# A change to a kernel

A Trainium2 kernel in Tile for eight cores. Each change is traced through the code before it is run; then its result is given, and at the end why.

## The inputs

From the reference program:

~~~python
kernel_name = 'mk_seq_postln_d1_jaxref_r4_25c299'
_drawn_inputs = setup_float32
def setup_float32(seed: int=0):
    np.random.seed(seed)
    _w = jnp.asarray
    def _L0_attn_setup():
        import jax, jax.numpy as jnp
        import numpy as np
        EPS = 1.1920929e-07
        NUM_HEADS = 16
        SOFTCAP = 50.0
        def rms_norm(x):
            return x * jax.lax.rsqrt(jnp.mean(x * x, axis=-1, keepdims=True) + EPS)
        key = jax.random.key(0)
        ks = jax.random.split(key, 5)
        B, S, D = (2, 512, 256)
        x = jax.random.normal(ks[0], (B, S, D), dtype=jnp.float32)
        w_q = jax.random.normal(ks[1], (D, D), dtype=jnp.float32) * 0.02
        w_k = jax.random.normal(ks[2], (D, D), dtype=jnp.float32) * 0.02
        w_v = jax.random.normal(ks[3], (D, D), dtype=jnp.float32) * 0.02
        w_o = jax.random.normal(ks[4], (D, D), dtype=jnp.float32) * 0.02
        return {'x': x, 'w_q': w_q, 'w_k': w_k, 'w_v': w_v, 'w_o': w_o}
    _L0_attn_in = _L0_attn_setup()
    def _L0_ffn_setup():
        import jax, jax.numpy as jnp
        import numpy as np
        EMB = 256
        FF = 4 * EMB
        def _ternary(w):
            scale = jnp.maximum(jnp.mean(jnp.abs(w)), 1e-08)
            w_t = jnp.clip(jnp.round(w / scale), -1.0, 1.0)
            return w + jax.lax.stop_gradient(w_t - w)
        key = jax.random.key(0)
        kx, k1, k2, kb1, kb2 = jax.random.split(key, 5)
        x = jax.random.normal(kx, (4, 512, EMB), dtype=jnp.float32)
        lim1 = 1.0 / np.sqrt(EMB)
        lim2 = 1.0 / np.sqrt(FF)
        W1 = jax.random.uniform(k1, (FF, EMB), jnp.float32, -lim1, lim1)
        b1 = jax.random.uniform(kb1, (FF,), jnp.float32, -lim1, lim1)
        W2 = jax.random.uniform(k2, (EMB, FF), jnp.float32, -lim2, lim2)
        b2 = jax.random.uniform(kb2, (EMB,), jnp.float32, -lim2, lim2)
        return {'x': x, 'W1': W1, 'b1': b1, 'W2': W2, 'b2': b2}
    _L0_ffn_in = _L0_ffn_setup()
    _d = {'L0_attn_x': _L0_attn_in['x'], 'L0_attn_w_q': _L0_attn_in['w_q'], 'L0_attn_w_k': _L0_attn_in['w_k'], 'L0_attn_w_v': _L0_attn_in['w_v'], 'L0_attn_w_o': _L0_attn_in['w_o'], 'L0_ffn_W1': _L0_ffn_in['W1'], 'L0_ffn_b1': _L0_ffn_in['b1'], 'L0_ffn_W2': _L0_ffn_in['W2'], 'L0_ffn_b2': _L0_ffn_in['b2']}
    _x0 = _d['L0_attn_x']
    _d['L0_attn_x'] = jax.random.normal(jax.random.fold_in(jax.random.key(0), 1), (4, 1024, 256), dtype=_x0.dtype)
    del _x0
    return _d
def setup_float32(seed=0):
    import zlib
    import numpy as np
    out = dict(_drawn_inputs(seed))
    spreads = {}
    factors = {'L0_attn_w_q': 5.643,
     'L0_attn_w_k': 5.554,
     'L0_attn_w_v': 4.208,
     'L0_attn_w_o': 4.227,
     'L0_ffn_b1': 23.418,
     'L0_ffn_b2': 64.0}
    for name, (base, spread) in spreads.items():
        noise = np.random.default_rng([zlib.crc32(name.encode()), seed]).standard_normal(out[name].shape)
        drawn = base * np.exp(spread * noise) if base else spread * noise
        out[name] = jnp.asarray(drawn.astype(out[name].dtype))
    for name, factor in factors.items():
        out[name] = (out[name] * factor).astype(out[name].dtype)
    return out
def setup_inputs():
    return {k: jnp.asarray(v).astype(jnp.bfloat16) for k, v in setup_float32(0).items()}
~~~

## The kernel

This version passes the check below.

~~~python
import numpy as np
import ml_dtypes
import concourse.bass as bass
import concourse.tile as tile
from concourse import mybir
from concourse.libnrt import logical_to_physical_core_id, PhysicalAddress
from concourse.replica_groups import get_dma_mask_from_physical
BF = mybir.dt.bfloat16
F32 = mybir.dt.float32
F16 = mybir.dt.float16
ALU = mybir.AluOpType
ACT = mybir.ActivationFunctionType
AX = mybir.AxisListType
S = 1024
D = 256
NQ = 512
EPS_RMS = 1.1920929e-07
EPS_LN = 1e-5
CAP = 50.0
SHIFT = 4.0
FF = 1024
ORDER = (3, 2, 1, 0)
def input_shard_spec():
    return {"L0_attn_x": (("core_a", "core_b"), None, None)}
def _consts():
    p = np.arange(128)
    b16 = (p[:, None] // 16 == p[None, :] // 16) / 16.0
    sel = np.zeros((4, 128, 128))
    for j in range(4):
        for i in range(16):
            for e in range(2):
                sel[e, 32 * j + i, 32 * j + 16 * e + i] = 1
                sel[2 + e, 32 * j + 16 + i, 32 * j + 16 * e + i] = 1
    i = np.arange(32)
    seen = [np.concatenate([2 * i[None, :] + r >= (p % 64)[:, None]] + 2 * [64 + 2 * i[None, :] + r >= p[:, None]], axis=1)
            for r in range(2)]
    par = np.zeros((128, 2))
    par[:, 0] = (p // 16) % 2 == 0
    par[:, 1] = (p // 16) % 2 == 1
    b = np.concatenate([b16, *seen, sel[0], sel[1], sel[2], sel[3]], axis=1)
    return b.astype(ml_dtypes.bfloat16), par.astype(np.float32)
def _plan(t):
    full = []
    for c in range(t):
        for j in range(4):
            bank = []
            for i in range(4):
                e, kb = divmod(4 * c + i, 2 * t)
                bank.append((e, kb, 0, 128, 0, 128 * i, 0, 128))
            full.append((j, bank))
    diag = []
    for j in range(4):
        bank = [(e, 2 * t, 0, 128, 0, 64 * e, 64, 64) for e in range(2)]
        for u in range(2):
            at, q = 128 + 96 * u, 64 * u
            for e in range(2):
                bank.append((e, 2 * t + u, 0, 64, 64 * e, at, q, 32))
                bank.append((e, 2 * t + u, 0, 128, 0, at + 32 + 32 * e, q + 32, 32))
        diag.append((j, bank))
    size = 2 if t < 2 else 3
    groups = [(512, full[i:i + size]) for i in range(0, len(full), size)]
    return groups + [(320, diag[0:2]), (320, diag[2:4])]
def kernel(tc, ins, outs):
    nc = tc.nc
    x = ins["L0_attn_x"]
    out = outs[0]
    pid = nc.partition_id()
    par_r = pid % 2
    cb, cp = _consts()
    cb_d = nc.inline_tensor(cb, name="const_b")
    cp_d = nc.inline_tensor(cp, name="const_p")
    from contextlib import ExitStack
    with ExitStack() as ctx, tc.manual_schedule():
        cst = ctx.enter_context(tc.sbuf_pool(name="cst", bufs=1))
        big = ctx.enter_context(tc.sbuf_pool(name="big", bufs=1))
        wk = ctx.enter_context(tc.sbuf_pool(name="wk", bufs=2))
        ident_t = cst.tile([128, 128], BF, name="ident_t")
        warm = cst.tile([128, 512], BF, name="warm")
        eps_r = cst.tile([128, 1], F32, name="eps_r")
        shift = cst.tile([128, 1], F32, name="shift")
        mhalf = cst.tile([128, 1], F32, name="mhalf")
        junk = cst.tile([128, 1], F32, name="junk")
        nc.gpsimd.memset(eps_r[:], EPS_RMS)
        nc.vector.memset(warm[:], 0.0)
        nc.gpsimd.memset(ident_t[:], 1.0)
        nc.gpsimd.affine_select(out=ident_t[:], in_=ident_t[:], pattern=[[-1, 128]], compare_op=ALU.is_equal,
                                fill=0.0, base=0, channel_multiplier=1)
        ident = ident_t[:]
        c_b = cst.tile([128, 832], BF, name="c_b")
        c_p = cst.tile([128, 2], F32, name="c_p")
        b16 = c_b[:, 0:128]
        xb = big.tile([128, 8, D], BF, name="xb")
        xv = x[0].rearrange("(k p) d -> p k d", p=128)
        wq = big.tile([128, 2, D], BF, name="wq")
        wkk = big.tile([128, 2, D], BF, name="wkk")
        wv = big.tile([128, 2, D], BF, name="wv")
        wo = big.tile([128, 2, D], BF, name="wo")
        w1 = big.tile([128, 8, D], BF, name="w1")
        w2 = big.tile([128, 2, FF], BF, name="w2")
        xq = big.tile([128, 4, D], BF, name="xq")
        nc.sync.dma_start(out=xb[:, 0:4, :], in_=xv[:, 0:4, :])
        nc.scalar.dma_start(out=wkk[:], in_=ins["L0_attn_w_k"].rearrange("(t p) d -> p t d", p=128))
        nc.sync.dma_start(out=xb[:, 4:8, :], in_=xv[:, 4:8, :])
        nc.scalar.dma_start(out=wq[:], in_=ins["L0_attn_w_q"].rearrange("(t p) d -> p t d", p=128))
        nc.sync.dma_start(out=c_b[:], in_=cb_d[:])
        nc.sync.dma_start(out=c_p[:], in_=cp_d[:])
        nc.sync.dma_start(out=wv[:], in_=ins["L0_attn_w_v"].rearrange("(t p) d -> p t d", p=128))
        nc.sync.dma_start(out=xq[:].unsqueeze(2), in_=x[0].rearrange("(t p two) d -> p t two d", p=128, two=2)[:, :, bass.ds(par_r, 1), :])
        nc.sync.dma_start(out=wo[:], in_=ins["L0_attn_w_o"].rearrange("(t p) d -> p t d", p=128))
        nc.sync.dma_start(out=w1[:], in_=ins["L0_ffn_W1"].rearrange("(t p) d -> p t d", p=128))
        nc.sync.dma_start(out=w2[:], in_=ins["L0_ffn_W2"].rearrange("(t p) f -> p t f", p=128))
        nc.scalar.activation(out=junk[:], in_=eps_r[:], func=ACT.Abs_reciprocal_sqrt)
        b1 = cst.tile([128, FF], BF, name="b1")
        b2 = cst.tile([128, D], BF, name="b2")
        ones_f = cst.tile([128, 128], F32, name="ones_f")
        ones_r = cst.tile([128, 256], BF, name="ones_r")
        vaug = big.tile([128, 8, 16, 32], BF, name="vaug")
        vlow = big.tile([128, 8, 16, 32], BF, name="vlow")
        nc.gpsimd.memset(shift[:], -SHIFT)
        nc.gpsimd.memset(mhalf[:], -0.5)
        nc.gpsimd.memset(vaug[:, :, :, 16:32], 1.0)
        nc.gpsimd.memset(b1[:], 0.0)
        nc.gpsimd.memset(b2[:], 0.0)
        nc.gpsimd.memset(ones_f[:], 1.0)
        nc.gpsimd.memset(ones_r[:], 1.0)
        nc.sync.dma_start(out=b1[0:1, :], in_=ins["L0_ffn_b1"].rearrange("(o f) -> o f", o=1))
        nc.sync.dma_start(out=b2[0:1, :], in_=ins["L0_ffn_b2"].rearrange("(o f) -> o f", o=1))
        recv = [big.tile([128, 8, D], BF, name=f"recv{t}") for t in range(4)]
        nc.gpsimd.memset(vlow[:], 0.0)
        nc.gpsimd.memset(recv[0][:], 0.0)
        cc = ctx.enter_context(tc.collective(
            replica_groups=[list(range(8))], shared_outs=[r[:] for r in recv], sems=4))
        xT = big.tile([128, 2, S], BF, name="xT")
        wqT = big.tile([128, 2, D], BF, name="wqT")
        wkT = big.tile([128, 2, D], BF, name="wkT")
        wvT = big.tile([128, 2, D], BF, name="wvT")
        woT = big.tile([128, 2, D], BF, name="woT")
        kT = big.tile([128, 2, S], BF, name="kT")
        qx = [big.tile([128, 2, NQ], BF, name=f"qx{e}") for e in range(2)]
        msk = cst.tile([128, 96], BF, name="msk")
        with tc.psum_pool(name="pro", bufs=1) as pro, tc.sbuf_pool(name="prow", bufs=3) as prow:
            def bank(dt, cols, tag="bank", bufs=6):
                return pro.tile([128, cols], dt, name=tag, tag=tag, bufs=bufs)
            def transpose_w(w, wT, tag="bank", bufs=6):
                ps = bank(BF, 1024, tag, bufs)
                for t in range(2):
                    for kt in range(2):
                        nc.tensor.transpose(ps[:, kt * 256 + t * 128: kt * 256 + t * 128 + 128],
                                            w[:, t, kt * 128:(kt + 1) * 128], ident)
                nc.vector.tensor_copy(out=wT[:], in_=ps[:, 0:512].rearrange("p (k d) -> p k d", k=2))
            def transpose_x(half):
                ps = bank(BF, 1024)
                for kt in range(2):
                    for bk in range(4):
                        nc.tensor.transpose(ps[:, kt * 512 + bk * 128:kt * 512 + (bk + 1) * 128],
                                            xb[:, half * 4 + bk, kt * 128:(kt + 1) * 128], ident)
                nc.vector.tensor_copy(out=xT[:, 0, half * 512:(half + 1) * 512], in_=ps[:, 0:512])
                if half == 0:
                    nc.scalar.copy(out=xT[:, 1, half * 512:(half + 1) * 512], in_=ps[:, 512:1024])
                else:
                    nc.vector.tensor_copy(out=xT[:, 1, half * 512:(half + 1) * 512], in_=ps[:, 512:1024])
            wps = bank(F32, 512)
            for _ in range(7):
                nc.tensor.matmul(wps[:], warm[:, 0:128], warm[:], start=True, stop=True)
            transpose_w(wkk, wkT)
            transpose_x(0)
            xTq = xT[:].rearrange("p k (i two) -> p k i two", two=2)
            def project(u):
                kind, T, half = u["kind"], u["T"], u["half"]
                ps = u["ps"] = bank(F32, 512, u["tag"], u["bufs"])
                for kt in range(2):
                    if kind == "k":
                        rhs = xT[:, kt, half * 512:(half + 1) * 512]
                        w = wkT
                    else:
                        rhs = xTq[:, kt, :, bass.ds(par_r, 1)].rearrange("p i o -> p (i o)")
                        w = wqT
                    nc.tensor.matmul(ps[:], w[:, kt, T * 128:(T + 1) * 128], rhs, start=kt == 0, stop=kt == 1)
                sq = u["sq"] = prow.tile([128, 512], BF, name="sq")
                nc.scalar.activation(out=sq[:], in_=ps[:], func=ACT.Square)
            def norm(u):
                kind, T, half, ps = u["kind"], u["T"], u["half"], u["ps"]
                ms = bank(F32, 512, u["tag"], u["bufs"])
                nc.tensor.matmul(ms[:], b16, u["sq"][:], start=True, stop=True)
                rs = prow.tile([128, 512], F32, name="rs")
                nc.scalar.activation(out=rs[:], in_=ms[:], func=ACT.Abs_reciprocal_sqrt, bias=eps_r[:])
                if kind == "k":
                    nc.vector.tensor_tensor(out=kT[:, T, half * 512:(half + 1) * 512], in0=ps[:], in1=rs[:], op=ALU.mult)
                else:
                    for e in range(2):
                        nc.vector.scalar_tensor_tensor(out=qx[e][:, T, :], in0=ps[:], scalar=c_p[:, e:e + 1],
                                                       in1=rs[:], op0=ALU.mult, op1=ALU.mult)
            units = [dict(kind=k, T=T, half=h, tag="bank", bufs=6) for T in range(2) for k, h in (("k", 0), ("k", 1), ("q", 0))]
            units[-1].update(tag="late", bufs=2)
            project(units[0])
            transpose_x(1)
            transpose_w(wq, wqT)
            nc.vector.tensor_copy(
                out=msk[:].unsqueeze(1),
                in_=c_b[:, 128:320].rearrange("p (two i) -> p two i", two=2)[:, bass.ds(par_r, 1), :])
            for i in range(1, 6):
                project(units[i])
                norm(units[i - 1])
                if i == 4:
                    transpose_w(wv, wvT)
            norm(units[5])
        psum = ctx.enter_context(tc.psum_pool(name="ps", bufs=1, reuse_waits="tile"))
        nc.scalar.activation(out=junk[:], in_=eps_r[:], func=ACT.Tanh)
        w1T = big.tile([128, 2, FF], BF, name="w1T")
        w2T = big.tile([128, 8, D], BF, name="w2T")
        def values(kb2):
            ps = psum.tile([128, 512], F32, name="v", tag="m" if kb2 % 2 == 0 else "acc")
            for u in range(2):
                kb = kb2 * 2 + u
                for kt in range(2):
                    nc.tensor.matmul(ps[:, u * 256:(u + 1) * 256], xT[:, kt, kb * 128:(kb + 1) * 128],
                                     wvT[:, kt, :], start=kt == 0, stop=kt == 1)
            nc.vector.tensor_copy(out=vaug[:, kb2 * 2:kb2 * 2 + 2, :, 0:16],
                                  in_=ps[:].rearrange("p (u h i) -> p u h i", u=2, h=16))
        def wo_weights():
            ps = psum.tile([128, 1024], BF, name="m", tag="m")
            for t in range(2):
                for kt in range(2):
                    nc.tensor.transpose(ps[:, kt * 256 + t * 128: kt * 256 + t * 128 + 128],
                                        wo[:, t, kt * 128:(kt + 1) * 128], ident)
            nc.vector.tensor_copy(out=woT[:], in_=ps[:, 0:512].rearrange("p (k d) -> p k d", k=2))
        def ternary(w, nm):
            flat = w[:].rearrange("p a b -> p (a b)")
            sums = cst.tile([128, 4], F32, name=f"sum{nm}")
            tot = cst.tile([128, 1], F32, name=f"tot{nm}")
            thr = cst.tile([128, 3], F32, name=f"thr{nm}")
            tn = big.tile([128, 2048], BF, name=f"tn{nm}")
            def absolute(pc):
                nc.vector.tensor_reduce(out=sums[:, pc:pc + 1], in_=flat[:, pc * 512:(pc + 1) * 512], axis=AX.X, op=ALU.add,
                                        apply_absolute_value=True)
            def total():
                nc.vector.tensor_reduce(out=tot[:], in_=sums[:], axis=AX.X, op=ALU.add)
            def threshold():
                pt = psum.tile([128, 512], F32, name="m", tag="m")
                nc.tensor.matmul(pt[:, 0:1], ones_f[:], tot[:], start=True, stop=True)
                nc.vector.tensor_scalar(out=thr[:, 0:1], in0=pt[:, 0:1], scalar1=1.0 / (FF * D), scalar2=1e-8, op0=ALU.mult, op1=ALU.max)
                nc.vector.tensor_scalar(out=thr[:, 1:2], in0=thr[:, 0:1], scalar1=0.5, scalar2=None, op0=ALU.mult)
                nc.vector.tensor_scalar(out=thr[:, 2:3], in0=thr[:, 0:1], scalar1=-0.5, scalar2=None, op0=ALU.mult)
            def cut(pc):
                sl = slice(pc * 512, (pc + 1) * 512)
                neg = wk.tile([128, 512], BF, name="neg")
                nc.vector.tensor_scalar(out=neg[:], in0=flat[:, sl], scalar1=thr[:, 2:3], scalar2=None, op0=ALU.is_lt)
                nc.vector.scalar_tensor_tensor(out=tn[:, sl], in0=flat[:, sl], scalar=thr[:, 1:2], in1=neg[:],
                                               op0=ALU.is_gt, op1=ALU.subtract)
            return tn, [lambda: (absolute(0), absolute(1)), lambda: (absolute(2), absolute(3), total()), threshold,
                        lambda: (cut(0), cut(1)), lambda: (cut(2), cut(3))]
        def w1_transpose(t1, kt):
            t1v = t1[:].rearrange("p (t d) -> p t d", t=8)
            ps = psum.tile([128, 1024], BF, name="m", tag="m")
            for ft in range(8):
                nc.tensor.transpose(ps[:, ft * 128:(ft + 1) * 128], t1v[:, ft, kt * 128:(kt + 1) * 128], ident)
            nc.vector.tensor_copy(out=w1T[:, kt, :], in_=ps[:])
        def w2_transpose(t2, f4):
            t2v = t2[:].rearrange("p (t f) -> p t f", t=2)
            ps = psum.tile([128, 1024], BF, name="m", tag="m")
            for u in range(4):
                for ot in range(2):
                    nc.tensor.transpose(ps[:, u * 256 + ot * 128:u * 256 + ot * 128 + 128],
                                        t2v[:, ot, (f4 * 4 + u) * 128:(f4 * 4 + u + 1) * 128], ident)
            nc.vector.tensor_copy(out=w2T[:, f4 * 4:(f4 + 1) * 4, :], in_=ps[:].rearrange("p (u d) -> p u d", u=4))
        selv = c_b[:, 320:832].rearrange("p (s m) -> p s m", s=4)
        class Tile:
            pass
        def make_tile(t):
            c = Tile()
            c.t = t
            c.plan = _plan(t)
            c.acc = [None, None]
            c.evs = [None, None]
            c.total = sum(len(bank) for _, g in c.plan for _, bank in g)
            c.left = [c.total, c.total]
            c.seen = set()
            c.yT = wk.tile([128, 2, 128], BF, name="yT", bufs=4)
            c.zT = wk.tile([128, 2, 128], BF, name="zT", bufs=4)
            c.h = wk.tile([128, 8, 128], F32, name="h", bufs=3) if t else None
            c.hT = wk.tile([128, 8, 128], BF, name="hT", bufs=4)
            return c
        class Pair:
            pass
        def scores(pr):
            pr.sc = []
            for c, T, cols, grp in pr.items:
                sc = psum.tile([128, 3, 512], F32, name="sc", tag="sc", bufs=2)
                for i in range(len(grp[0][1])):
                    for b, (j, bank) in enumerate(grp):
                        e, kb, k0, kn, p0, col, q0, w = bank[i]
                        q0 += 128 * c.t
                        nc.tensor.matmul(sc[p0:p0 + kn, b, col:col + w],
                                         kT[32 * j:32 * j + 32, T, kb * 128 + k0:kb * 128 + k0 + kn],
                                         qx[e][32 * j:32 * j + 32, T, q0:q0 + w], start=True, stop=True)
                pr.sc.append(sc)
        def tanhs(pr):
            pr.th = wk.tile([128, 3072], F16, name="th", bufs=3)
            at = 0
            pr.spans = []
            for (c, T, cols, grp), sc in zip(pr.items, pr.sc):
                n = cols * len(grp)
                nc.scalar.activation(out=pr.th[:, at:at + n].rearrange("p (b w) -> p b w", w=cols),
                                     in_=sc[:, 0:len(grp), 0:cols], func=ACT.Tanh, scale=1.0 / (4.0 * CAP))
                pr.spans.append(at)
                at += n
            pr.size = at
        def exps(pr):
            pr.pt = wk.tile([128, 3072], BF, name="pt", bufs=3)
            nc.scalar.activation(out=pr.pt[:, 0:pr.size], in_=pr.th[:, 0:pr.size], func=ACT.Exp, scale=CAP, bias=shift[:])
        def masks(pr):
            for (c, T, cols, grp), at in zip(pr.items, pr.spans):
                if cols == 320:
                    view = pr.pt[:, at:at + cols * len(grp)].rearrange("p (b w) -> p b w", w=cols)
                    v = view[:, :, 128:320].rearrange("p b (u w) -> p b u w", u=2)
                    nc.vector.tensor_tensor(out=v, in0=v, op=ALU.mult,
                                            in1=msk[:].unsqueeze(1).unsqueeze(1).to_broadcast([128, len(grp), 2, 96]))
        def pv(pr):
            for (c, T, cols, grp), at in zip(pr.items, pr.spans):
                view = pr.pt[:, at:at + cols * len(grp)].rearrange("p (b w) -> p b w", w=cols)
                if c.acc[T] is None:
                    c.acc[T] = psum.tile([128, 2, 256], F32, name="acc", tag="acc")
                acc = c.acc[T]
                for i in range(len(grp[0][1])):
                    for b, (j, bank) in enumerate(grp):
                        e, kb, k0, kn, p0, col, q0, w = bank[i]
                        h = 8 * T + 2 * j + e
                        c.left[T] -= 1
                        first = (T, j) not in c.seen
                        c.seen.add((T, j))
                        val = vlow if kn == 64 else vaug
                        nc.tensor.matmul(acc[32 * j:32 * j + 32, e, q0:q0 + w], val[:, kb, h, :],
                                         view[:, b, col:col + w], start=first, stop=c.left[T] < 4,
                                         skip_group_check=True)
                if c.left[T] == 0:
                    ev = c.evs[T] = wk.tile([128, 2, 128], BF, name="ev", bufs=2)
                    nc.vector.tensor_copy(out=ev[:], in_=acc[:, :, 0:128])
                    tasks.append((normalize, c, T))
                    if T == 1:
                        tasks.append((attn_out, c))
                        tasks.append((normed_rows, c))
                        if c.t:
                            tasks.append((hidden, c, 0))
                            tasks.append((hidden, c, 4))
        def normalize(c, T):
            ev = c.evs[T]
            yl = psum.tile([128, 2, 128], F32, name="m", tag="m")
            for k in (1, 0):
                for e in range(2):
                    nc.tensor.matmul(yl[:, k, :], selv[:, 2 * k + e, :], ev[:, e, :], start=e == 0, stop=e == 1)
            rl = wk.tile([128, 128], F32, name="rl")
            nc.vector.reciprocal(out=rl[:], in_=yl[:, 1, :])
            nc.vector.tensor_tensor(out=c.yT[:, T, :], in0=yl[:, 0, :], in1=rl[:], op=ALU.mult)
        def statistics(src):
            st = wk.tile([128, 6], F32, name="st", bufs=4)
            mv = wk.tile([128, 2], F32, name="mv", bufs=4)
            ve = wk.tile([128, 1], F32, name="ve", bufs=4)
            rstd = wk.tile([128, 1], F32, name="rstd", bufs=4)
            nc.vector.bn_stats(out=st[:], in_=src)
            nc.vector.bn_aggr(out=mv[:], in_=st[:])
            nc.gpsimd.tensor_scalar(out=ve[:], in0=mv[:, 1:2], scalar1=EPS_LN, scalar2=None, op0=ALU.add)
            nc.gpsimd.tensor_tensor(out=rstd[:], in0=ve[:], in1=mhalf[:], op=ALU.pow)
            return mv, rstd
        def attn_out(c):
            wops = psum.tile([128, 512], F32, name="m", tag="m")
            for J in range(2):
                nc.tensor.matmul(wops[:, 0:256], c.yT[:, J, :], woT[:, J, :], start=J == 0, stop=J == 1)
            c.r = wk.tile([128, 256], F32, name="r", bufs=3)
            nc.vector.tensor_tensor(out=c.r[:], in0=wops[:, 0:256], in1=xq[:, c.t, :], op=ALU.add)
            c.st = statistics(c.r[:])
        def normed_rows(c):
            mv, rstd = c.st
            zb = wk.tile([128, 256], BF, name="zb", bufs=3)
            nc.vector.tensor_scalar(out=zb[:], in0=c.r[:], scalar1=mv[:, 0:1], scalar2=rstd[:], op0=ALU.subtract, op1=ALU.mult)
            tp = psum.tile([128, 1024], BF, name="m", tag="m")
            for kt in range(2):
                nc.tensor.transpose(tp[:, kt * 128:(kt + 1) * 128], zb[:, kt * 128:(kt + 1) * 128], ident)
            c.z = wk.tile([128, 256], F32, name="z", bufs=4)
            nc.vector.tensor_scalar(out=c.z[:], in0=c.r[:], scalar1=mv[:, 0:1], scalar2=rstd[:], op0=ALU.subtract, op1=ALU.mult)
            nc.vector.tensor_copy(out=c.zT[:], in_=tp[:, 0:256].rearrange("p (k q) -> p k q", k=2))
        def up(hp, c, f):
            for u in range(4):
                ft = f + u
                nc.tensor.matmul(hp[:, u, :], b1[:, ft * 128:(ft + 1) * 128], ones_r[:, 0:128], start=True, stop=False)
                for kt in range(2):
                    nc.tensor.matmul(hp[:, u, :], w1T[:, kt, ft * 128:(ft + 1) * 128], c.zT[:, kt, :], start=False, stop=kt == 1)
        def hidden(c, f):
            hp = psum.tile([128, 4, 128], F32, name="m", tag="m")
            up(hp, c, f)
            nc.vector.tensor_copy(out=c.h[:, f:f + 4, :], in_=hp[:])
        def down(fp, c, f):
            if f == 0:
                nc.tensor.matmul(fp, ones_r[:, 0:128], b2[:], start=True, stop=False)
            for ft in range(f, f + 4):
                nc.tensor.matmul(fp, c.hT[:, ft, :], w2T[:, ft, :], start=False, stop=ft == 7)
        def residual(fp, c):
            c.r2 = wk.tile([128, 256], F32, name="r2", bufs=3)
            nc.vector.tensor_tensor(out=c.r2[:], in0=fp, in1=c.z[:], op=ALU.add)
            c.st2 = statistics(c.r2[:])
        def result(c):
            mv, rstd = c.st2
            c.ob = big.tile([128, D], BF, name=f"ob{c.t}")
            nc.vector.tensor_scalar(out=c.ob[:], in0=c.r2[:], scalar1=mv[:, 0:1], scalar2=rstd[:], op0=ALU.subtract, op1=ALU.mult)
        def store(tl):
            ov = out[:, 256 * tl:256 * (tl + 1), :].rearrange("b (p two) d -> p b (two d)", two=2)
            nc.sync.dma_start(out=ov, in_=recv[tl][:].rearrange("p (b two) d -> p b (two d)", two=2))
        def ship(c):
            slot = c.t
            inc = cc.remote_dma_broadcast_einops(recv[slot][:], c.ob[:], remote_sem=cc.sems[slot], repeat="R p f -> S p R f")
            cc.wait_inc(cc.sems[slot], inc, acquire=[recv[slot][:]])
            store(slot)
        def ship_root(c):
            slot = c.t
            for arm in tc.SwitchCoreId([mybir.EngineType.Pool], n=256):
                rank = arm.logical % 8
                root = logical_to_physical_core_id(arm.logical - rank, arm.node_id_4, trn_type="TRN2")
                pa = PhysicalAddress.from_phys(root, node_id=arm.node_id_4)
                mask = get_dma_mask_from_physical(int(arm) % 128, root)
                use = [e for e in range(16) if mask >> e & 1][:8]
                cc.remote_dma(recv[slot][:, rank, :], c.ob[:], remote_sem=cc.sems[slot], pid=pa.pnc,
                              routing_id=pa.rid, dma_engine_mask=sum(1 << e for e in use))
                if rank == 0:
                    cc.wait_inc(cc.sems[slot], 64, acquire=[recv[slot][:]])
        t1, tasks1 = ternary(w1, "1")
        t2, tasks2 = ternary(w2, "2")
        tasks = [(wo_weights,)] + [(f,) for f in tasks1] + [(w1_transpose, t1, 0), (w1_transpose, t1, 1)] \
            + [(f,) for f in tasks2] + [(w2_transpose, t2, 0), (w2_transpose, t2, 1)]
        def run(n=1):
            for _ in range(n):
                if tasks:
                    f, *a = tasks.pop(0)
                    f(*a)
        tiles = [make_tile(t) for t in ORDER]
        pairs = []
        for c in tiles:
            mine = [(c, T, cols, grp) for T in range(2) for cols, grp in c.plan]
            for i in range(0, len(mine), 2):
                pr = Pair()
                pr.items = mine[i:i + 2]
                pairs.append(pr)
        scores(pairs[0])
        tanhs(pairs[0])
        values(0)
        values(1)
        scores(pairs[1])
        values(2)
        values(3)
        for e in range(2):
            nc.gpsimd.tensor_copy(out=vlow[64 * e:64 * e + 64].rearrange("p k (h e) i -> p k h e i", e=2)[:, :, :, e, :],
                                  in_=vaug[0:64].rearrange("p k (h e) i -> p k h e i", e=2)[:, :, :, e, :])
        last = len(pairs) - 1
        for i, pr in enumerate(pairs):
            if i < last:
                tanhs(pairs[i + 1])
            exps(pr)
            if i + 2 <= last:
                scores(pairs[i + 2])
            if i < last:
                run()
            masks(pr)
            pv(pr)
            if i < last:
                run()
        c3, c2, c1, c0 = tiles
        while tasks and tasks[0][1] is not c0:
            run()
        for c in (c3, c2, c1):
            nc.scalar.activation(out=c.hT[:], in_=c.h[:], func=ACT.Gelu)
        fps = psum.tile([128, 3, 512], F32, name="sc", tag="sc", bufs=2)
        hps = psum.tile([128, 3, 512], F32, name="sc", tag="sc", bufs=2)
        fp = [hps[:, 2, 0:256]] + [fps[:, k, 0:256] for k in range(3)]
        while tasks and tasks[0][0] is not attn_out:
            run()
        run()
        down(fp[3], c3, 0)
        down(fp[3], c3, 4)
        run()
        assert not tasks
        residual(fp[3], c3)
        down(fp[2], c2, 0)
        for f in (0, 4):
            hp = hps[:, f // 4, :].rearrange("p (u q) -> p u q", u=4)
            up(hp, c0, f)
            nc.scalar.activation(out=c0.hT[:, f:f + 4, :], in_=hp, func=ACT.Gelu)
        result(c3)
        ship(c3)
        down(fp[2], c2, 4)
        residual(fp[2], c2)
        down(fp[1], c1, 0)
        down(fp[0], c0, 0)
        down(fp[0], c0, 4)
        down(fp[1], c1, 4)
        result(c2)
        ship(c2)
        residual(fp[0], c0)
        residual(fp[1], c1)
        result(c0)
        result(c1)
        ship(c1)
        ship_root(c0)
        store(0)
~~~

## The check

Each version is built for the chip and then run in the instruction-level simulator with its race detector on. The run must end, and the outputs must be finite and agree with the reference within bounds. A version can fail by a data race, a semaphore race, a deadlock, NaN or inf, wrong values, a read of memory that it has not written, or a refusal by the build. The simulator fills memory that was never written with NaN and refuses most reads of bytes that still belong to an earlier tile. Tile gives a tile its slot at its first write; tiles of one tag take their slots in the order in which the code first writes them, while other ready work may be reordered; a deadlock over slots is found when the kernel is built.

## Change 1, to the kernel above

~~~diff
--- before.py
+++ after.py
@@ -19,7 +19,7 @@
 CAP = 50.0
 SHIFT = 4.0
 FF = 1024
-ORDER = (3, 2, 1, 0)
+ORDER = (0, 1, 2, 3)
 def input_shard_spec():
     return {"L0_attn_x": (("core_a", "core_b"), None, None)}
 def _consts():
@@ -46,16 +46,17 @@
             bank = []
             for i in range(4):
                 e, kb = divmod(4 * c + i, 2 * t)
-                bank.append((e, kb, 0, 128, 0, 128 * i, 0, 128))
+                bank.append((e, kb, 128 * i, 0, 128, False))
             full.append((j, bank))
     diag = []
     for j in range(4):
-        bank = [(e, 2 * t, 0, 128, 0, 64 * e, 64, 64) for e in range(2)]
+        bank = [(e, 2 * t, 64 * e, 64, 64, False) for e in range(2)]
         for u in range(2):
             at, q = 128 + 96 * u, 64 * u
             for e in range(2):
-                bank.append((e, 2 * t + u, 0, 64, 64 * e, at, q, 32))
-                bank.append((e, 2 * t + u, 0, 128, 0, at + 32 + 32 * e, q + 32, 32))
+                bank.append((e, 2 * t + u, at, q, 32, True))
+            for e in range(2):
+                bank.append((e, 2 * t + u, at + 32 + 32 * e, q + 32, 32, False))
         diag.append((j, bank))
     size = 2 if t < 2 else 3
     groups = [(512, full[i:i + size]) for i in range(0, len(full), size)]
@@ -111,6 +112,8 @@
         nc.sync.dma_start(out=w2[:], in_=ins["L0_ffn_W2"].rearrange("(t p) f -> p t f", p=128))
         nc.scalar.activation(out=junk[:], in_=eps_r[:], func=ACT.Abs_reciprocal_sqrt)
         b1 = cst.tile([128, FF], BF, name="b1")
+        b1c = cst.tile([8, 128], BF, name="b1c")
+        b1T = cst.tile([128, 8], F32, name="b1T")
         b2 = cst.tile([128, D], BF, name="b2")
         ones_f = cst.tile([128, 128], F32, name="ones_f")
         ones_r = cst.tile([128, 256], BF, name="ones_r")
@@ -119,15 +122,15 @@
         nc.gpsimd.memset(shift[:], -SHIFT)
         nc.gpsimd.memset(mhalf[:], -0.5)
         nc.gpsimd.memset(vaug[:, :, :, 16:32], 1.0)
-        nc.gpsimd.memset(b1[:], 0.0)
-        nc.gpsimd.memset(b2[:], 0.0)
-        nc.gpsimd.memset(ones_f[:], 1.0)
-        nc.gpsimd.memset(ones_r[:], 1.0)
+        nc.gpsimd.memset(vlow[:], 0.0)
+        nc.vector.memset(ones_f[:], 1.0)
+        nc.vector.memset(ones_r[:], 1.0)
+        nc.vector.memset(b1[:], 0.0)
         nc.sync.dma_start(out=b1[0:1, :], in_=ins["L0_ffn_b1"].rearrange("(o f) -> o f", o=1))
-        nc.sync.dma_start(out=b2[0:1, :], in_=ins["L0_ffn_b2"].rearrange("(o f) -> o f", o=1))
+        nc.sync.dma_start(out=b1c[:], in_=ins["L0_ffn_b1"].rearrange("(t p) -> t p", p=128))
+        nc.sync.dma_start(out=b2[:], in_=ins["L0_ffn_b2"].rearrange("(o f) -> o f", o=1).to_broadcast([128, D]))
         recv = [big.tile([128, 8, D], BF, name=f"recv{t}") for t in range(4)]
-        nc.gpsimd.memset(vlow[:], 0.0)
-        nc.gpsimd.memset(recv[0][:], 0.0)
+        nc.gpsimd.memset(recv[ORDER[-1]][:], 0.0)
         cc = ctx.enter_context(tc.collective(
             replica_groups=[list(range(8))], shared_outs=[r[:] for r in recv], sems=4))
         xT = big.tile([128, 2, S], BF, name="xT")
@@ -136,7 +139,9 @@
         wvT = big.tile([128, 2, D], BF, name="wvT")
         woT = big.tile([128, 2, D], BF, name="woT")
         kT = big.tile([128, 2, S], BF, name="kT")
+        qf = big.tile([128, 2, NQ], BF, name="qf")
         qx = [big.tile([128, 2, NQ], BF, name=f"qx{e}") for e in range(2)]
+        kz = big.tile([128, 2, 8, 128], BF, name="kz")
         msk = cst.tile([128, 96], BF, name="msk")
         with tc.psum_pool(name="pro", bufs=1) as pro, tc.sbuf_pool(name="prow", bufs=3) as prow:
             def bank(dt, cols, tag="bank", bufs=6):
@@ -166,50 +171,61 @@
             transpose_x(0)
             xTq = xT[:].rearrange("p k (i two) -> p k i two", two=2)
             def project(u):
-                kind, T, half = u["kind"], u["T"], u["half"]
+                kind, T, half, n = u["kind"], u["T"], u["half"], u["n"]
                 ps = u["ps"] = bank(F32, 512, u["tag"], u["bufs"])
                 for kt in range(2):
                     if kind == "k":
                         rhs = xT[:, kt, half * 512:(half + 1) * 512]
                         w = wkT
                     else:
-                        rhs = xTq[:, kt, :, bass.ds(par_r, 1)].rearrange("p i o -> p (i o)")
+                        rhs = xTq[:, kt, half * 256:(half + 1) * 256, bass.ds(par_r, 1)].rearrange("p i o -> p (i o)")
                         w = wqT
-                    nc.tensor.matmul(ps[:], w[:, kt, T * 128:(T + 1) * 128], rhs, start=kt == 0, stop=kt == 1)
+                    nc.tensor.matmul(ps[:, 0:n], w[:, kt, T * 128:(T + 1) * 128], rhs, start=kt == 0, stop=kt == 1)
                 sq = u["sq"] = prow.tile([128, 512], BF, name="sq")
-                nc.scalar.activation(out=sq[:], in_=ps[:], func=ACT.Square)
+                nc.scalar.activation(out=sq[:, 0:n], in_=ps[:, 0:n], func=ACT.Square)
             def norm(u):
-                kind, T, half, ps = u["kind"], u["T"], u["half"], u["ps"]
+                kind, T, half, n, ps = u["kind"], u["T"], u["half"], u["n"], u["ps"]
                 ms = bank(F32, 512, u["tag"], u["bufs"])
-                nc.tensor.matmul(ms[:], b16, u["sq"][:], start=True, stop=True)
+                nc.tensor.matmul(ms[:, 0:n], b16, u["sq"][:, 0:n], start=True, stop=True)
                 rs = prow.tile([128, 512], F32, name="rs")
-                nc.scalar.activation(out=rs[:], in_=ms[:], func=ACT.Abs_reciprocal_sqrt, bias=eps_r[:])
+                nc.scalar.activation(out=rs[:, 0:n], in_=ms[:, 0:n], func=ACT.Abs_reciprocal_sqrt, bias=eps_r[:])
+                dst = kT if kind == "k" else qf
+                dst = dst[:, T, half * n:(half + 1) * n]
+                nc.vector.tensor_tensor(out=dst, in0=ps[:, 0:n], in1=rs[:, 0:n], op=ALU.mult)
                 if kind == "k":
-                    nc.vector.tensor_tensor(out=kT[:, T, half * 512:(half + 1) * 512], in0=ps[:], in1=rs[:], op=ALU.mult)
+                    eng = nc.vector if (T, half) == (0, 0) else nc.gpsimd
+                    low = dst.rearrange("p (k c) -> p k c", c=128)[:, :, 0:64]
+                    for e in range(2):
+                        eng.tensor_scalar(out=kz[:, T, 4 * half:4 * half + 4, 64 * e:64 * e + 64], in0=low,
+                                          scalar1=c_p[:, e:e + 1], scalar2=None, op0=ALU.mult)
                 else:
                     for e in range(2):
-                        nc.vector.scalar_tensor_tensor(out=qx[e][:, T, :], in0=ps[:], scalar=c_p[:, e:e + 1],
-                                                       in1=rs[:], op0=ALU.mult, op1=ALU.mult)
-            units = [dict(kind=k, T=T, half=h, tag="bank", bufs=6) for T in range(2) for k, h in (("k", 0), ("k", 1), ("q", 0))]
-            units[-1].update(tag="late", bufs=2)
+                        nc.vector.tensor_scalar(out=qx[e][:, T, half * n:(half + 1) * n], in0=dst,
+                                                scalar1=c_p[:, e:e + 1], scalar2=None, op0=ALU.mult)
+            units = [dict(kind=k, T=T, half=h, n=n, tag="bank", bufs=6)
+                     for h in range(2) for T in range(2) for k, n in (("k", 512), ("q", 256))]
+            for u in units[-1:]:
+                u.update(tag="late", bufs=2)
             project(units[0])
+            transpose_w(wq, wqT)
             transpose_x(1)
-            transpose_w(wq, wqT)
+            project(units[1])
+            norm(units[0])
             nc.vector.tensor_copy(
                 out=msk[:].unsqueeze(1),
                 in_=c_b[:, 128:320].rearrange("p (two i) -> p two i", two=2)[:, bass.ds(par_r, 1), :])
-            for i in range(1, 6):
+            for i in range(2, len(units)):
                 project(units[i])
                 norm(units[i - 1])
                 if i == 4:
                     transpose_w(wv, wvT)
-            norm(units[5])
+            norm(units[-1])
         psum = ctx.enter_context(tc.psum_pool(name="ps", bufs=1, reuse_waits="tile"))
         nc.scalar.activation(out=junk[:], in_=eps_r[:], func=ACT.Tanh)
         w1T = big.tile([128, 2, FF], BF, name="w1T")
         w2T = big.tile([128, 8, D], BF, name="w2T")
         def values(kb2):
-            ps = psum.tile([128, 512], F32, name="v", tag="m" if kb2 % 2 == 0 else "acc")
+            ps = psum.tile([128, 512], F32, name="v", tag="m")
             for u in range(2):
                 kb = kb2 * 2 + u
                 for kt in range(2):
@@ -217,13 +233,19 @@
                                      wvT[:, kt, :], start=kt == 0, stop=kt == 1)
             nc.vector.tensor_copy(out=vaug[:, kb2 * 2:kb2 * 2 + 2, :, 0:16],
                                   in_=ps[:].rearrange("p (u h i) -> p u h i", u=2, h=16))
+            for e in range(2):
+                nc.gpsimd.tensor_copy(
+                    out=vlow[64 * e:64 * e + 64, 2 * kb2:2 * kb2 + 2].rearrange("p k (h e) i -> p k h e i", e=2)[:, :, :, e, :],
+                    in_=vaug[0:64, 2 * kb2:2 * kb2 + 2].rearrange("p k (h e) i -> p k h e i", e=2)[:, :, :, e, :])
         def wo_weights():
             ps = psum.tile([128, 1024], BF, name="m", tag="m")
             for t in range(2):
                 for kt in range(2):
                     nc.tensor.transpose(ps[:, kt * 256 + t * 128: kt * 256 + t * 128 + 128],
                                         wo[:, t, kt * 128:(kt + 1) * 128], ident)
+            nc.tensor.transpose(ps[:, 512:520], b1c[:], ident[0:8, 0:8])
             nc.vector.tensor_copy(out=woT[:], in_=ps[:, 0:512].rearrange("p (k d) -> p k d", k=2))
+            nc.vector.tensor_copy(out=b1T[:], in_=ps[:, 512:520])
         def ternary(w, nm):
             flat = w[:].rearrange("p a b -> p (a b)")
             sums = cst.tile([128, 4], F32, name=f"sum{nm}")
@@ -277,7 +299,7 @@
             c.seen = set()
             c.yT = wk.tile([128, 2, 128], BF, name="yT", bufs=4)
             c.zT = wk.tile([128, 2, 128], BF, name="zT", bufs=4)
-            c.h = wk.tile([128, 8, 128], F32, name="h", bufs=3) if t else None
+            c.h = wk.tile([128, 8, 128], F32, name="h", bufs=3) if t != ORDER[-1] else None
             c.hT = wk.tile([128, 8, 128], BF, name="hT", bufs=4)
             return c
         class Pair:
@@ -288,11 +310,13 @@
                 sc = psum.tile([128, 3, 512], F32, name="sc", tag="sc", bufs=2)
                 for i in range(len(grp[0][1])):
                     for b, (j, bank) in enumerate(grp):
-                        e, kb, k0, kn, p0, col, q0, w = bank[i]
+                        e, kb, col, q0, w, shared = bank[i]
                         q0 += 128 * c.t
-                        nc.tensor.matmul(sc[p0:p0 + kn, b, col:col + w],
-                                         kT[32 * j:32 * j + 32, T, kb * 128 + k0:kb * 128 + k0 + kn],
-                                         qx[e][32 * j:32 * j + 32, T, q0:q0 + w], start=True, stop=True)
+                        if shared and e:
+                            continue
+                        keys = kz[32 * j:32 * j + 32, T, kb, :] if shared else kT[32 * j:32 * j + 32, T, kb * 128:(kb + 1) * 128]
+                        rhs = qf if shared else qx[e]
+                        nc.tensor.matmul(sc[:, b, col:col + w], keys, rhs[32 * j:32 * j + 32, T, q0:q0 + w], start=True, stop=True)
                 pr.sc.append(sc)
         def tanhs(pr):
             pr.th = wk.tile([128, 3072], F16, name="th", bufs=3)
@@ -323,25 +347,25 @@
                 acc = c.acc[T]
                 for i in range(len(grp[0][1])):
                     for b, (j, bank) in enumerate(grp):
-                        e, kb, k0, kn, p0, col, q0, w = bank[i]
+                        e, kb, col, q0, w, shared = bank[i]
                         h = 8 * T + 2 * j + e
                         c.left[T] -= 1
                         first = (T, j) not in c.seen
                         c.seen.add((T, j))
-                        val = vlow if kn == 64 else vaug
+                        val = vlow if shared else vaug
                         nc.tensor.matmul(acc[32 * j:32 * j + 32, e, q0:q0 + w], val[:, kb, h, :],
                                          view[:, b, col:col + w], start=first, stop=c.left[T] < 4,
                                          skip_group_check=True)
                 if c.left[T] == 0:
-                    ev = c.evs[T] = wk.tile([128, 2, 128], BF, name="ev", bufs=2)
+                    ev = c.evs[T] = wk.tile([128, 2, 128], BF, name="ev", bufs=3)
                     nc.vector.tensor_copy(out=ev[:], in_=acc[:, :, 0:128])
                     tasks.append((normalize, c, T))
                     if T == 1:
                         tasks.append((attn_out, c))
                         tasks.append((normed_rows, c))
-                        if c.t:
-                            tasks.append((hidden, c, 0))
-                            tasks.append((hidden, c, 4))
+                        if c.h is not None:
+                            later.append((hidden, c, 0))
+                            later.append((hidden, c, 4))
         def normalize(c, T):
             ev = c.evs[T]
             yl = psum.tile([128, 2, 128], F32, name="m", tag="m")
@@ -378,21 +402,24 @@
             c.z = wk.tile([128, 256], F32, name="z", bufs=4)
             nc.vector.tensor_scalar(out=c.z[:], in0=c.r[:], scalar1=mv[:, 0:1], scalar2=rstd[:], op0=ALU.subtract, op1=ALU.mult)
             nc.vector.tensor_copy(out=c.zT[:], in_=tp[:, 0:256].rearrange("p (k q) -> p k q", k=2))
-        def up(hp, c, f):
+            nc.gpsimd.tensor_tensor(out=c.z[:], in0=c.z[:], in1=b2[:], op=ALU.add)
+        def bias(hp, f):
             for u in range(4):
-                ft = f + u
-                nc.tensor.matmul(hp[:, u, :], b1[:, ft * 128:(ft + 1) * 128], ones_r[:, 0:128], start=True, stop=False)
+                nc.tensor.matmul(hp[:, u, :], b1[:, (f + u) * 128:(f + u + 1) * 128], ones_r[:, 0:128], start=u == 0, stop=False,
+                                 skip_group_check=True)
+        def up(hp, c, f, biased=False):
+            for u in range(4):
                 for kt in range(2):
-                    nc.tensor.matmul(hp[:, u, :], w1T[:, kt, ft * 128:(ft + 1) * 128], c.zT[:, kt, :], start=False, stop=kt == 1)
+                    nc.tensor.matmul(hp[:, u, :], w1T[:, kt, (f + u) * 128:(f + u + 1) * 128], c.zT[:, kt, :],
+                                     start=kt == 0 and not biased, stop=kt == 1, skip_group_check=biased)
         def hidden(c, f):
             hp = psum.tile([128, 4, 128], F32, name="m", tag="m")
             up(hp, c, f)
-            nc.vector.tensor_copy(out=c.h[:, f:f + 4, :], in_=hp[:])
+            nc.vector.tensor_tensor(out=c.h[:, f:f + 4, :], in0=hp[:], in1=b1T[:, f:f + 4].unsqueeze(2).to_broadcast([128, 4, 128]),
+                                    op=ALU.add)
         def down(fp, c, f):
-            if f == 0:
-                nc.tensor.matmul(fp, ones_r[:, 0:128], b2[:], start=True, stop=False)
             for ft in range(f, f + 4):
-                nc.tensor.matmul(fp, c.hT[:, ft, :], w2T[:, ft, :], start=False, stop=ft == 7)
+                nc.tensor.matmul(fp, c.hT[:, ft, :], w2T[:, ft, :], start=ft == 0, stop=ft == 7)
         def residual(fp, c):
             c.r2 = wk.tile([128, 256], F32, name="r2", bufs=3)
             nc.vector.tensor_tensor(out=c.r2[:], in0=fp, in1=c.z[:], op=ALU.add)
@@ -423,13 +450,15 @@
                     cc.wait_inc(cc.sems[slot], 64, acquire=[recv[slot][:]])
         t1, tasks1 = ternary(w1, "1")
         t2, tasks2 = ternary(w2, "2")
-        tasks = [(wo_weights,)] + [(f,) for f in tasks1] + [(w1_transpose, t1, 0), (w1_transpose, t1, 1)] \
+        tasks = [(values, 1), (values, 2), (values, 3), (wo_weights,)]
+        later = [(f,) for f in tasks1] + [(w1_transpose, t1, 0), (w1_transpose, t1, 1)] \
             + [(f,) for f in tasks2] + [(w2_transpose, t2, 0), (w2_transpose, t2, 1)]
-        def run(n=1):
-            for _ in range(n):
-                if tasks:
-                    f, *a = tasks.pop(0)
+        def run(*queues):
+            for q in queues:
+                if q:
+                    f, *a = q.pop(0)
                     f(*a)
+                    return
         tiles = [make_tile(t) for t in ORDER]
         pairs = []
         for c in tiles:
@@ -440,14 +469,8 @@
                 pairs.append(pr)
         scores(pairs[0])
         tanhs(pairs[0])
+        scores(pairs[1])
         values(0)
-        values(1)
-        scores(pairs[1])
-        values(2)
-        values(3)
-        for e in range(2):
-            nc.gpsimd.tensor_copy(out=vlow[64 * e:64 * e + 64].rearrange("p k (h e) i -> p k h e i", e=2)[:, :, :, e, :],
-                                  in_=vaug[0:64].rearrange("p k (h e) i -> p k h e i", e=2)[:, :, :, e, :])
         last = len(pairs) - 1
         for i, pr in enumerate(pairs):
             if i < last:
@@ -456,46 +479,48 @@
             if i + 2 <= last:
                 scores(pairs[i + 2])
             if i < last:
-                run()
+                run(tasks, later)
             masks(pr)
             pv(pr)
             if i < last:
-                run()
-        c3, c2, c1, c0 = tiles
-        while tasks and tasks[0][1] is not c0:
-            run()
-        for c in (c3, c2, c1):
+                run(later, tasks)
+        ca, cb, cd, cz = tiles
+        while later:
+            run(later)
+        for c in (ca, cb, cd):
             nc.scalar.activation(out=c.hT[:], in_=c.h[:], func=ACT.Gelu)
         fps = psum.tile([128, 3, 512], F32, name="sc", tag="sc", bufs=2)
         hps = psum.tile([128, 3, 512], F32, name="sc", tag="sc", bufs=2)
         fp = [hps[:, 2, 0:256]] + [fps[:, k, 0:256] for k in range(3)]
-        while tasks and tasks[0][0] is not attn_out:
-            run()
-        run()
-        down(fp[3], c3, 0)
-        down(fp[3], c3, 4)
-        run()
+        hp = [hps[:, k, :].rearrange("p (u q) -> p u q", u=4) for k in range(2)]
+        for f in range(2):
+            bias(hp[f], 4 * f)
+        while tasks[0][0] is not attn_out:
+            run(tasks)
+        run(tasks)
+        down(fp[1], ca, 0)
+        down(fp[1], ca, 4)
+        run(tasks)
         assert not tasks
-        residual(fp[3], c3)
-        down(fp[2], c2, 0)
-        for f in (0, 4):
-            hp = hps[:, f // 4, :].rearrange("p (u q) -> p u q", u=4)
-            up(hp, c0, f)
-            nc.scalar.activation(out=c0.hT[:, f:f + 4, :], in_=hp, func=ACT.Gelu)
-        result(c3)
-        ship(c3)
-        down(fp[2], c2, 4)
-        residual(fp[2], c2)
-        down(fp[1], c1, 0)
-        down(fp[0], c0, 0)
-        down(fp[0], c0, 4)
-        down(fp[1], c1, 4)
-        result(c2)
-        ship(c2)
-        residual(fp[0], c0)
-        residual(fp[1], c1)
-        result(c0)
-        result(c1)
-        ship(c1)
-        ship_root(c0)
-        store(0)
+        residual(fp[1], ca)
+        for f in range(2):
+            up(hp[f], cz, 4 * f, biased=True)
+            nc.scalar.activation(out=cz.hT[:, 4 * f:4 * f + 4, :], in_=hp[f], func=ACT.Gelu)
+        result(ca)
+        ship(ca)
+        down(fp[2], cb, 0)
+        down(fp[2], cb, 4)
+        residual(fp[2], cb)
+        down(fp[0], cz, 0)
+        down(fp[0], cz, 4)
+        down(fp[3], cd, 0)
+        down(fp[3], cd, 4)
+        result(cb)
+        ship(cb)
+        residual(fp[0], cz)
+        residual(fp[3], cd)
+        result(cz)
+        result(cd)
+        ship(cd)
+        ship_root(cz)
+        store(cz.t)
~~~

### Trace

1. Hunks in order.
   - `ORDER` becomes (0, 1, 2, 3).
   - `_plan` entries become `(e, kb, col, q0, w, shared)`.
   - `b1c` [8,128] and `b1T` [128,8] are added. `b2` is loaded by a broadcast DMA. Memsets move, and `recv[ORDER[-1]]` is cleared.
   - `qf` (2 KiB) and `kz` (4 KiB) are added.
   - `project`/`norm` take a width `n`; there are 8 units, and only the last is on `late`.
   - `values` uses only tag `m` and fills `vlow` per block pair.
   - `wo_weights` also transposes `b1c`.
   - `scores`/`pv` use shared columns; `ev` gets 3 slots.
   - `hidden` tasks go to `later`; `bias`/`up`/`down` and `c.z` take the biases differently.
   - Two queues and a new tail on `fps`/`hps`.

2. `_plan`, t=0: `full` is empty and the diag bank has 8 entries. Columns are 0:64 and 64:128; u=0 gives 128:160 (both e), 160:192, 192:224; u=1 gives 224:256, 256:288, 288:320. Does skipping `if shared and e` leave a hole? The e=0 matmul has `keys` = `kz[...]`, 128 keys wide, so it writes all 128 partitions of those 32 columns. All 320 columns that `tanhs` reads are written.

3. Are shared values right? `kz[..., 64e:64e+64]` is the low 64 keys times `c_p[:, e]`, which keeps head e's 16 rows. The moving operand is unmasked `qf`. Output partition p<64 is therefore head 0, key p, and p>=64 is head 1, key p-64. `vlow` for head e holds V only in partitions 64e..64e+63 and zeros elsewhere. This is the old layout.

4. `norm`: for k, `dst` is `kT[:, T, half*512:...]`; `low` is [128,4,64] and the output `kz[:, T, 4*half:4*half+4, 64e:64e+64]` is [128,4,64]. For q, n=256 and halves 0:256 and 256:512 fill `qf` and both `qx`. Every half is written for both T. The gpsimd operands are all SBUF, which the Trainium skill's GPSIMD page requires. Unit 1 (q, T0, h0) needs `wqT`, transposed just before it, and `xT` columns 0..511 from `transpose_x(0)`.

5. Prologue slots: the `bank` sequence is wps, wkT, x0, ps0, wq, x1 (six), then ps1, ms0, ps2, ms1, and so on. Could ms1 meet a ps0 still held? `norm(units[0])`, its last reader, is already issued. At i=4, ps4, ms3 and the wv transpose follow readers of ps1, ms0 and ps2, all issued earlier. ps7 and ms7 take the two `late` slots. No cycle.

6. Queues. Pair counts per tile are 2, 4, 5, 6: 17 pairs, last=16. `tasks` pops at i=0..3 are values 1, 2, 3 and wo_weights. Pair 0 and pair 1 use kb 0,1 only, filled by `values(0)`. Pair 3 is the first diag of tile 1 (kb 2,3), after `values(1)` at i=0. Tile 2 starts at pair 6 and tile 3 at pair 11, long after `values(3)` at i=2. No V block is read before its write, and the `vlow` copies follow in the same function.

7. Does `hidden` ever precede `normed_rows`? `later` starts with 14 entries, popped at i=0..13; `hidden(c0,0)` comes at i=14 and `hidden(c0,4)` at i=15. `tasks` reaches normed_rows of tile 0 at i=7, tile 1 at i=11, tile 2 at i=15. The other four hiddens run in `while later`. All `zT` are written first, as are `w1T` and `b1T`. Left in `tasks`: two normalizes, attn_out and normed_rows of tile 3; the tail drains exactly these, so `assert not tasks` holds.

8. `ev` with 3 slots: writes at i=0,1,3,5,8,10,13,16; reads by normalize at i=4,5,8,9,12,13 and the tail. The write at 5 needs the read of 4; at 8, that of 5; at 10, that of 8; at 13, that of 9; at 16, that of 12. Each read is issued earlier.

9. `acc`: the first matmul per (T, j) has start set, later ones do not. The Trainium skill's PSUM page states that `first_mm` clears bits over the whole bank for the written quadrants, and that a matmul without it overwrites where the bit is clear. For tile 0 the first is e=0, q 64:128; e=1 and q 0:64 then overwrite, and u=1 adds kb 1 to 64:128. Both e, q 0:128, are covered before the `ev` copy.

10. `bias`/`up` on `hps` banks 0 and 1: start only at u=0, so u=1..3 overwrite on cleared bits; `up(..., biased=True)` uses start False throughout and adds. Does another start hit those banks between? `down(fp[1], ca)` is `fps` bank 0, and the normalize/attn_out work is on `m`. No. `b1` is zero outside row 0, so the product with ones is b1 itself. `fp[0]` is `hps` bank 2, with its own start at ft=0.

11. `sc` order: `fps` is requested first but `hps` is written first by `bias`. Slots go at first write; two slots suit the two tiles, and the earlier score tiles' tanhs are issued.

12. Biases: `b1c[t,p]` = b1[128t+p]; its transpose into `ps[:, 512:520]` is [128,8], an even 2-byte run starting on a 4-byte boundary, inside the 2 KiB bank. `b1T[:, f:f+4]` broadcast over queries matches `hp[p,u,q]`. `b2` is added to `c.z` on gpsimd, which touches SBUF only; `zT` comes from `zb`, so the FFN input is not shifted. `b2` has all 128 rows by DMA, so the dropped memset leaves no gap.

13. Other tags: `h` has 3 slots for tiles 0,1,2; `cz.h` is None and never read. `r2` has 3: the fourth, `residual(fp[3], cd)`, follows `result(ca)`. `mv` has 4: the eight uses each follow the reader four back.

14. Shipping: slots 0,1,2 are broadcast and fully received; slot 3 goes to the root, and `recv[3]` is the cleared one that non-root cores store. `store(cz.t)` is store(3). Each semaphore keeps one use. `cb` is rebound only after `cb_d` was made.

15. SBUF growth is about 7 KiB on a total well under the limit.

16. No fault stands. The riskiest new access is the biased accumulation into `hps`, closed by `start=u == 0` followed by start False on a bank nothing else writes. The next is shared scores against `vlow`, closed by the 64e placement in `values`. A small doubt stays on the broadcast form of the `b2` DMA. The forecast is a pass.

Verdict before the run: it passes the check (chance of passing: 84 in 100).

### Result

The version passed the check.

## Why change 1 passed

A near version deadlocked:

~~~text
concourse.bass_interp.DeadlockException: Deadlock detected!
Tile late_318 (needed by I-319, InstMatmult from kernel.py::189) is waiting for a slot of tag 'late' (without tag= or offset=, a tile's tag is its name) of pool 'pro' (bufs=2); all of that tag's slots are held by late_301, late_313.
If the tiles on a line above must be live at the same time, raise bufs= for their tag or give some of them another tag.
Core 0, ins I-321, InstActivation from kernel.py::191 deadlocked waiting for instruction I-319, InstMatmult from kernel.py::189 to complete in instruction I-321
[cut]
~~~

From that version to this one (the hunks that bear on the fault; 5 others are left out):

~~~diff
--- before.py
+++ after.py
@@ -205,5 +205,5 @@
             units = [dict(kind=k, T=T, half=h, n=n, tag="bank", bufs=6)
                      for h in range(2) for T in range(2) for k, n in (("k", 512), ("q", 256))]
-            for u in units[-2:]:
+            for u in units[-1:]:
                 u.update(tag="late", bufs=2)
             project(units[0])
~~~

The place that could most easily have broken is the tail of the prologue. For the last two units the loop writes ps6, ms5, ps7, ms6, and `norm(units[-1])` then writes ms7. The multiply in `norm` reads a unit's `ps` together with `rs`, which is made from that unit's `ms`, so a `ps` slot stays held until its own `ms` has had a slot.

`for u in units[-1:]` gives tag `late` only to unit 7. ps7 and ms7 fit its two slots, while ps6 and ms6 use `bank`, whose six slots hold them because the readers of earlier tiles are already issued.

The near version had `units[-2:]`. Its `late` order is ps6, ps7, ms6, ms7. ms6 needs a third slot, ps6 is freed only after ms6 is used, and ps7 only after ms7. The message says this: late_318, needed by matmul I-319, waits while "all of that tag's slots are held by late_301, late_313". By write order these are likely ms6, ps6 and ps7. Activation I-321, waiting on I-319, is likely the `Abs_reciprocal_sqrt` on ms6.

The deciding rule comes from the message and the code: a tag with `bufs=2` cannot give a third tile a slot while both holders still wait for that tile or a later one.

On a chip. No chip run of this version is shown, and a pass in the simulator leaves that open.

The trace in hindsight. The forecast was right. Step 5 decided it with "ps7 and ms7 take the two `late` slots", which is the count the near version breaks; the last step nevertheless ranked the biased accumulation as the riskiest access. One count in step 2 is false, though its columns and its conclusion hold: "the diag bank has 8 entries". It has 10: two with w=64, plus four for each of two u. Eight is the number of score matmuls left after the two `shared and e` skips; `pv` runs all 10. Step 15 called the SBUF total "well under the limit" without forming it; the pass settles that, and the doubt on the broadcast form of the `b2` DMA, for the build and the simulator.

To carry over. When units of a software-pipelined loop move to another PSUM tag, list that tag's tiles in write order and check that no tile needs a slot whose holders are freed only by that tile or a later one.
